# A change to a kernel

A Trainium2 kernel in raw Bass. Each change is traced through the code before it is run; then its result is given, and at the end why.

## The inputs

From the reference program:

~~~python
kernel_name = 'mk_macaron_d1_jaxref_r4_f77b80'
~~~

The reference program's inputs, by name, type and shape:

~~~text
L0_attn_x: float32 [2, 4096, 256]
L0_attn_Wq: float32 [256, 256]
L0_attn_bq: float32 [256]
L0_attn_Wk: float32 [256, 256]
L0_attn_bk: float32 [256]
L0_attn_Wv: float32 [256, 256]
L0_attn_bv: float32 [256]
L0_attn_Wo: float32 [256, 256]
L0_attn_bo: float32 [256]
L0_ffn_mix_kernel: float32 [3, 256]
L0_ffn_W1: float32 [9, 256, 64]
L0_ffn_b1: float32 [9, 64]
L0_ffn_W2: float32 [9, 64, 256]
L0_ffn_b2: float32 [9, 256]
L0_ffn_Wo1: float32 [256, 64]
L0_ffn_bo1: float32 [64]
L0_ffn_Wo2: float32 [64, 9]
L0_ffn_bo2: float32 [9]
L0_ffn_gamma: float32 [256]
L0_ffn_beta: float32 [256]
~~~

## The kernel

This version passes the check below. Parts that the changes do not touch are left out, as marked.

~~~python
import concourse.bass as bass
from concourse import mybir
from contextlib import ExitStack
F32 = mybir.dt.float32
F16 = mybir.dt.float16
BF16 = mybir.dt.bfloat16
ALU = mybir.AluOpType
ACT = mybir.ActivationFunctionType
AX = mybir.AxisListType
P = 128
B, S, D = 2, 4096, 256
NP, DM = 9, 64
DC = D // P
TT = 512
SUB = TT // P
NTT = B * S // TT
# ... lines 17 to 29 left out
STATS, ROWS, MIX, ROUTE, HIDDEN = 6, 5, 3, 2, 1
# ... lines 31 to 37 left out
def macaron(nc, x, Wq, bq, Wk, bk, Wv, bv, Wo, bo, mix, W1, b1, W2, b2, Wo1, bo1, Wo2, bo2,
            gamma, beta, out):
    x1 = nc.dram_tensor("x1_scratch", (B, S, D), F32, kind="Internal").ap()
    x2 = nc.dram_tensor("x2_scratch", (B, S, D), F32, kind="Internal").ap()
# ... lines 42 to 46 left out
    with ctx:
        def sb(name, shape, dt=F32):
            return ctx.enter_context(nc.sbuf_tensor(name, shape, dt))
        def sem(name):
            return ctx.enter_context(nc.semaphore(name))
        def cols(a, at, n):
            return a[:, bass.ds(at, n)]
# ... lines 54 to 75 left out
        off_s = f1.take(8)
        b1_s = f1.take(8)
        X_AT = RING * SUB * TT - NT * SUB * D
        assert f1.at <= X_AT
        X = R1[:, X_AT:]
        N = R3[:, :]
        xm = f2.take(DC * TT)
        xhi = f2.take(XBUF * DC * TT, F16)
        xlo = f2.take(XBUF * DC * TT, F16)
        hb = f2.take(2 * TT)
        mask = f2.take(2 * HC * TT, F16)
        square = f2.take(SUB * D, BF16)
        hm = f2.take((HC + 1) * TT)
        hhi = f2.take(2 * HC * TT, F16)
        hlo = f2.take(2 * HC * TT, F16)
        a1, a2, a3 = Region(R1), Region(R2), Region(R3)
        ring = a1.take(RING * SUB * TT)
        KT_hi = a2.take(DC * S, F16)
        KT_lo = a2.take(DC * S, F16)
        KV_hi = a2.take(S // P * D, F16)
        KV_lo = a2.take(S // P * D, F16)
        q_hi = a3.take(2 * DC * TT, F16)
        q_lo = a3.take(2 * DC * TT, F16)
        pf = a3.take(2 * TT)
        p_hi = a3.take(SUB * TT, F16)
        p_lo = a3.take(SUB * TT, F16)
        U_hi = a3.take(DC * TT, F16)
        U_lo = a3.take(DC * TT, F16)
        xr = a3.take(SUB * D)
# ... lines 105 to 112 stand in the diff
        w1_lo = sb("w1_lo", [P, DC, HC * P], F16)
        w2_hi = sb("w2_hi", [P, HC, D], F16)
        w2_lo = sb("w2_lo", [P, HC, D], F16)
        w2_twice = sb("w2_twice", [P, D], F16)
        wqk_hi = sb("wqk_hi", [P, DC, D], F16)
        wqk_lo = sb("wqk_lo", [P, DC, D], F16)
        wvo_hi = sb("wvo_hi", [P, DC, D + 8], F16)
        wvo_lo = sb("wvo_lo", [P, DC, D + 8], F16)
        wo2 = sb("wo2", [DM + 1, NP])
        b1c = sb("b1c", [P, HC])
        bo1c = sb("bo1c", [DM, 1])
        kmix = sb("kmix", [P, DC, 3])
        gamma_b = sb("gamma_b", [P, D])
        beta_b = sb("beta_b", [P, D])
        bo_b = sb("bo_b", [P, D])
        ident = sb("ident", [P, P])
        ident16 = sb("ident16", [P, P], F16)
        tri = sb("tri", [P, P])
        prio = sb("prio", [P, SUB, NP])
        half = sb("half", [P, SUB])
        th = sb("th", [DM + 1, TT])
        oh = sb("oh", [P, SUB, 2, NP], F16)
        oh_t = sb("oh_t", [2 * NP, TT], F16)
        r_max = sb("r_max", [P, SUB])
        r_eq = sb("r_eq", [P, SUB, NP])
        r_pr = sb("r_pr", [P, SUB, NP])
        r_top = sb("r_top", [P, SUB])
        w2_mean = sb("w2_mean", [P, HC])
# ... lines 141 to 149 left out
        veps = sb("veps", [P, SETS, SUB])
        neg = sb("neg", [P, SETS, SUB])
        shift = sb("shift", [P, SETS, SUB])
        key_rstd = sb("key_rstd", [P, EARLY, SUB])
        key_shift = sb("key_shift", [P, EARLY, SUB])
        PS = ctx.enter_context(nc.psum_tensor("PS", [P, 8, TT], F32))
        H_BANKS = 3
        ps_h, ps_o, ps_n = PS[:, 0:H_BANKS, :], PS[:, 4:6, :], PS[:, 6:8, :]
        ps_route = PS[:, 3, 0:SUB * 16].rearrange("p (u e) -> p u e", u=SUB)[:, :, 0:NP]
        ps_oh = PS[:, 3, TT // 2:].bitcast(F16)
        ps_s, ps_u, ps_x = PS[:, 0:4, :], PS[:, 4:6, :], PS[:, 6:8, :]
        waited = sem("waited")
        weights_in, w2_in, w2_cleared = sem("weights_in"), sem("w2_in"), sem("w2_cleared")
        attention_weights_in = sem("attention_weights_in")
        pool_const, fold_step, folded, woT_psum = sem("pool_const"), sem("fold_step"), sem("folded"), sem("woT_psum")
        fold_sums_done, wqk_hi_done, fold_done = sem("fold_sums_done"), sem("wqk_hi_done"), sem("fold_done")
        woT_done, wqk_psum, wvo_psum = sem("woT_done"), sem("wqk_psum"), sem("wvo_psum")
        x_in = [sem(f"x_in{i}") for i in range(NT)]
        kmix_ready, w1_step, w2_step = sem("kmix_ready"), sem("w1_step"), sem("w2_step")
        w1_ready, w2_ready = sem("w1_ready"), sem("w2_ready")
        n_stat, n_var, n_eps, n_rstd, n_neg, n_shift, n_done = (
            sem("n_" + s) for s in ("stat", "var", "eps", "rstd", "neg", "shift", "done"))
        a_stat, a_var, a_eps, a_rstd, a_neg, a_part, a_shift, a_done = (
            sem("a_" + s) for s in ("stat", "var", "eps", "rstd", "neg", "part", "shift", "done"))
        nT_psum, nT_done, edges_set = sem("nT_psum"), sem("nT_done"), sem("edges_set")
        xa_done, mix_part, mix_done = sem("xa_done"), sem("mix_part"), sem("mix_done")
        xhi_done, xlo_done = sem("xhi_done"), sem("xlo_done")
        h0_psum, h_psum, hb_done, tanh_done = sem("h0_psum"), sem("h_psum"), sem("hb_done"), sem("tanh_done")
# ... lines 178 to 184 stand in the diff
        scaled_done, xb_done, x1_done, stored = sem("scaled_done"), sem("xb_done"), sem("x1_done"), sem("stored")
        last_psum, last_y, last_sq, last_eps = sem("last_psum"), sem("last_y"), sem("last_sq"), sem("last_eps")
        last_rstd, last_scaled, last_added = sem("last_rstd"), sem("last_scaled"), sem("last_added")
        last_stored = [sem(f"last_stored{u}") for u in range(SUB)]
        a_hi, a_lo, aT_psum, aT_hi, aT_lo = sem("a_hi"), sem("a_lo"), sem("aT_psum"), sem("aT_hi"), sem("aT_lo")
        q_psum, q_hi_done, spare_free = sem("q_psum"), sem("q_hi_done"), [sem("spare_free0"), sem("spare_free1")]
        s_psum, abs_done, tri_done, max_done = sem("s_psum"), sem("abs_done"), sem("tri_done"), sem("max_done")
        maxT_psum, maxrow_psum = sem("maxT_psum"), sem("maxrow_psum")
        sub_done, exp_done, phi_done, plo_done = sem("sub_done"), sem("exp_done"), sem("phi_done"), sem("plo_done")
        u_hi_done, wvo_step = sem("u_hi_done"), sem("wvo_step")
        pv_done, u_done, out_psum, rden_done = sem("pv_done"), sem("u_done"), sem("out_psum"), sem("rden_done")
        a_in = sem("a_in")
        f_in = [sem(f"f_in{i}") for i in range(EARLY)]
        f_stat, f_var, f_eps, f_rstd, f_neg, f_shift, f_scaled = (
            sem("f_" + s) for s in ("stat", "var", "eps", "rstd", "neg", "shift", "scaled"))
        a_rows = [sem(f"a_rows{i}") for i in range(EARLY)]
        xr_in, x2_done, x2_stored = sem("xr_in"), sem("x2_done"), sem("x2_stored")
        x2_sums, x1_sums = sem("x2_sums"), sem("x1_sums")
        block = ctx.enter_context(nc.Block())
        W1_LOADS, W2_LOADS, ATTENTION_LOADS = 10, 6, 8
        POOL_CONSTS = NP + 6
        def wait_apart(eng, semaphore, value):
            eng.wait_ge(semaphore, value)
            eng.sem_inc(waited, 1)
        BLOCKS = SUB * NT * (NT + 1) // 2
        def within(eng, value, largest):
            if isinstance(value, int):
                return value
            return eng.snap(nc.s_assert_within(value, 0, largest, skip_runtime_bounds_check_because="loop bounds"))
        def blocks(eng, b, j, m):
            return within(eng, b * BLOCKS + 2 * (j * (j + 1)) + SUB * m, B * BLOCKS)
# ... lines 216 to 239 left out
        def rows4(a):
            return a.rearrange("p (u d) -> p u d", u=SUB)
# ... lines 242 to 277 left out
        def x_rows(t):
            return cols(X, t % NT * SUB * D, SUB * D)
# ... lines 280 to 302 left out
        FIRST_SET = 2
# ... lines 304 to 306 left out
        for ph in range(2):
            for t in turns():
                h_order += [(use(ph, t + HIDDEN), c) for c in range(1, HC)] if on(t + HIDDEN) else []
# ... lines 310 to 323 left out
        def _(sp):
            def load(dst, src, landed, columns=False):
                sp.dma_start(dst, src, allow_slow_non_contiguous=columns).then_inc(landed, 16)
            def load_weights():
# ... lines 328 to 347 left out
                load(beta_b[:, :], beta.partition_broadcast(P), w2_in)
# ... lines 349 to 358 left out
            def ffn(ph, src, dst):
                def load_rows(t):
                    sp.dma_start(rows4(x_rows(t)), dram_tile(src, t)).then_inc(x_in[t % NT], 16)
                def spread(t):
# ... lines 363 to 371 left out
                    if g % MASKS == MASKS - 1:
                        sp.wait_ge(third_cleared, ph + 1)
                    sp.wait_ge(oh_stored, 16 * (g + 1))
                    sp.dma_start(m[DM:P, :, :], there[0:NP:2, :].unsqueeze(0).to_broadcast([DM, HC, TT]))\
                        .then_inc(mask_in[g % MASKS], 16)
                    sp.dma_start(m[0:DM, 1:, :], there[1:NP:2, :].unsqueeze(0).to_broadcast([DM, HC - 1, TT]))\
                        .then_inc(mask_in[g % MASKS], 16)
                    sp.dma_start(m[0:2 * NP, 0, :], there).then_inc(mask_in[g % MASKS], 16)
                def store(t):
# ... lines 381 to 384 left out
                    sp.dma_start(dram_tile(dst, t), rows4(n_rows(t))).then_inc(stored, 16)
# ... lines 386 to 394 left out
                for t in turns():
                    if on(t + ROUTE):
                        spread(t + ROUTE)
                    if ph == 1 and t == -ROUTE:
                        last = B * NT - 1
                        sp.wait_ge(x2_sums, SUB * last + SUB)
                        sp.dma_start(dram_tile(x2_t, last), rows4(xr)).then_inc(x2_stored, 16)
# ... lines 402 to 414 left out
            def load_first(src, i, tiles):
                for t in tiles:
                    sp.dma_start(rows4(rows_in[t]), dram_tile(src, i + t)).then_inc(f_in[t], 16)
            def attention(b):
                def load_keys(t):
                    sp.dma_start(rows4(rows_in[t]), dram_tile(x1_t, b * NT + t)).then_inc(a_in, 16)
                def load_residual(j, rows=xr):
# ... lines 422 to 424 left out
                    sp.dma_start(rows4(rows), dram_tile(x1_t, s)).then_inc(xr_in, 16)
                def store(j, rows=xr):
                    s = b * NT + j
                    sp.wait_ge(x2_sums, SUB * s + SUB)
                    sp.dma_start(dram_tile(x2_t, s), rows4(rows)).then_inc(x2_stored, 16)
# ... lines 430 to 448 left out
                first = (x1_t, (b + 1) * NT) if b + 1 < B else (x2_t, 0)
# ... lines 450 to 457 left out
                if b == B - 1:
                    sp.wait_ge(pv_done, blocks(sp, b, NT - 1, 2) + SUB)
                    for t in range(EARLY, NT):
                        sp.dma_start(rows4(x_rows(t)), dram_tile(x2_t, t)).then_inc(x_in[t % NT], 16)
# ... lines 462 to 465 left out
            for b in range(B):
# ... lines 467 to 472 left out
        def _(pool):
# ... lines 474 to 479 left out
            for e in range(NP):
                g.memset(prio[:, :, e:e + 1], float(NP - e)).then_inc(pool_const, 1)
            pool.wait_ge(pool_const, NP + 4)
            g.affine_select(out=ident[:, :], in_=ident[:, :], compare_op=ALU.not_equal, fill=1.0,
                            base=0, pattern=[[-1, P]], channel_multiplier=1).then_inc(pool_const, 1)
            g.affine_select(out=tri[:, :], in_=tri[:, :], compare_op=ALU.is_ge, fill=MASKED,
                            base=0, pattern=[[1, P]], channel_multiplier=-1).then_inc(pool_const, 1)
            def inverse_root(var_ready, eps_done, rstd_done, i, value, scale=1.0):
                wait_apart(pool, var_ready, value)
                g.tensor_scalar(veps[:, i, :], mv[:, i, :, 1], scale ** -2, EPS * scale ** -2, ALU.mult, ALU.add)\
                    .then_inc(eps_done, 1)
                pool.wait_ge(eps_done, value)
                g.tensor_tensor(rstd[:, i, :], veps[:, i, :], half[:, :], ALU.pow).then_inc(rstd_done, 1)
            def norm_scale(value, i, sems, scale=1.0):
                var_ready, eps_done, rstd_done, neg_done, shift_done = sems
                inverse_root(var_ready, eps_done, rstd_done, i, value, scale)
                g.tensor_scalar(neg[:, i, :], mv[:, i, :, 0], -1.0, None, ALU.mult).then_inc(neg_done, 1)
                wait_apart(pool, neg_done, value)
                pool.wait_ge(rstd_done, value)
                g.tensor_tensor(shift[:, i, :], neg[:, i, :], rstd[:, i, :], ALU.mult).then_inc(shift_done, 1)
            def ffn(ph):
                def result_scale(t):
                    k = use(ph, t)
                    pool.wait_ge(sq_done, k + 1)
                    g.tensor_scalar(y_var[:, :], y_sq[:, :], 1.0 / D, EPS, ALU.mult, ALU.add).then_inc(r_eps, 1)
                    pool.wait_ge(r_eps, k + 1)
                    if k >= 1:
                        pool.wait_ge(scaled_done, k)
# ... lines 508 to 520 stand in the diff
                    g.tensor_tensor(cols(xlo, at, DC * TT), xm, cols(xhi, at, DC * TT), ALU.subtract)\
                        .then_inc(xlo_done, 1)
                def residual_added(t):
                    k = use(ph, t)
                    pool.wait_ge(scaled_done, k + 1)
                    pool.wait_ge(xb_done, 16 * (k + 1))
                    if k >= 1:
                        pool.wait_ge(x1_done, 16 * k)
                    g.dma_start(n_rows(t), x_rows(t), accum_op=ALU.add).then_inc(x1_done, 16)
                def row_scale(u):
                    pool.wait_ge(last_sq, u + 1)
                    g.tensor_scalar(last_var_s[:, u:u + 1], y_sq[:, u:u + 1], 1.0 / D, EPS, ALU.mult, ALU.add)\
                        .then_inc(last_eps, 1)
                    pool.wait_ge(last_eps, u + 1)
                    g.tensor_tensor(last_rstd_s[:, u:u + 1], last_var_s[:, u:u + 1], half[:, u:u + 1], ALU.pow)\
                        .then_inc(last_rstd, 1)
                def turn(t):
                    if on(t - 1) and not by_rows(ph, t - 1):
                        result_scale(t - 1)
                    if t >= 0 and mix_on(ph, t + MIX):
                        mixed_low(t + MIX)
                    if on(t) and (ph == 0 or t < NTT - 1):
                        residual(t)
                    if ph == 1 and t == NTT - 2:
                        residual(NTT - 1)
                    if by_rows(ph, t):
                        row_scale(0)
                        row_scale(1)
                    if on(t - 1) and not by_rows(ph, t - 1) and not left_over(ph, t - 1):
# ... lines 550 to 565 left out
            def attention(b):
                def key_scale(t, i):
# ... lines 568 to 572 left out
                    g.tensor_scalar(shift[:, i, :], shift[:, i, :], XS * BETA, None, ALU.add).then_inc(a_shift, 1)
# ... lines 574 to 585 left out
            def first_scales(n, tiles):
                for t in tiles:
# ... lines 588 to 591 left out
                    g.tensor_scalar(key_shift[:, t, :], shift[:, i, :], XS, XS * BETA, ALU.mult, ALU.add)\
                        .then_inc(f_scaled, 1)
            ffn(0)
            for b in range(B):
# ... lines 596 to 598 left out
        def _(dve):
# ... lines 600 to 615 left out
            def w2_means():
                dve.wait_ge(w2_in, 16 * W2_LOADS)
                v.tensor_reduce(w2_mean[:, :], w2_s.rearrange("p (c d) -> p c d", c=HC), AX.X, ALU.add)\
                    .then_inc(w2_step, 1)
                v.tensor_scalar(gamma_b[:, :], gamma_b[:, :], 0.5, None, ALU.mult)
                v.tensor_scalar(beta_b[:, :], beta_b[:, :], 0.5, None, ALU.mult)
                dve.wait_ge(w2_step, 1)
                v.tensor_scalar(w2_mean[:, :], w2_mean[:, :], -1.0 / D, None, ALU.mult).then_inc(w2_step, 1)
            def w2_centred():
                dve.wait_ge(w2_step, 2)
                for c in range(HC):
                    ins = v.tensor_scalar(cols(w2_s, c * D, D), cols(w2_s, c * D, D), w2_mean[:, c:c + 1], None, ALU.add)
# ... lines 628 to 630 left out
            def w2_lows():
                dve.wait_ge(w2_step, 4)
                v.scalar_tensor_tensor(out=w2l, in0=w2_s, scalar=WS, in1=w2h, op0=ALU.mult, op1=ALU.subtract)\
                    .then_inc(w2_ready, 1)
            def fold_offsets():
# ... lines 636 to 642 left out
                v.scalar_tensor_tensor(out=off_s[:, 0:3 * DC], in0=off_s[:, 0:3 * DC], scalar=-1.0 / D,
                                       in1=bqkv_s[:, 0:3 * DC], op0=ALU.mult, op1=ALU.add).then_inc(fold_step, 1)
            def fold_products():
# ... lines 646 to 651 left out
                for c in range(DC):
                    ins = v.scalar_tensor_tensor(out=wvo_f[:, c, :], in0=bo_b[:, :], scalar=1.0 / (D * BETA),
                                                 in1=PS[:, 6, c * D:(c + 1) * D], op0=ALU.mult, op1=ALU.add)
# ... lines 655 to 677 left out
            def first_moments(n, t):
                if n < B:
# ... lines 680 to 687 left out
            def mixed_before(ph, t, c):
                dve.wait_ge(xa_done, DC * use(ph, t) + c + 1)
                v.scalar_tensor_tensor(out=cols(xm, c * TT, TT), in0=cols(nT, c * NTC + t % NT * TT, TT),
                                       scalar=kmix[:, c, 0:1], in1=cols(xm, c * TT, TT), op0=ALU.mult, op1=ALU.add)\
                    .then_inc(mix_part, 1)
            def mixed_behind(ph, t, c):
# ... lines 694 to 696 left out
                v.scalar_tensor_tensor(out=cols(xm, c * TT, TT), in0=cols(nT, c * NTC + t % NT * TT + 2, TT),
                                       scalar=kmix[:, c, 2:3], in1=cols(xm, c * TT, TT), op0=ALU.mult, op1=ALU.add)\
# ... lines 699 to 710 left out
            def clear_third():
                v.memset(mask_chunk(MASKS - 1, 0)[0:DM, :], 0.0).then_inc(third_cleared, 1)
# ... lines 713 to 723 left out
            def output(s, u, rows=xr):
# ... lines 725 to 730 left out
                v.scalar_tensor_tensor(out=cols(rows, u * D, D), in0=banks[:, u % 2, 0:D],
                                       scalar=rden[:, u:u + 1], in1=cols(rows, u * D, D),
                                       op0=ALU.mult, op1=ALU.add).then_inc(x2_done, 1)
# ... lines 734 to 736 left out
            def ffn(ph):
# ... lines 738 to 744 left out
                def input_sum(t, u):
# ... lines 746 to 750 left out
                    ins = v.bn_stats(st[:, rows_set(ph, t), u, :], cols(x_rows(t), u * D, D))
# ... lines 752 to 763 left out
                def result(t):
                    dve.wait_ge(o_psum, use(ph, t) + 1)
                    v.scalar_tensor_tensor(out=n_rows(t), in0=out_banks(t).rearrange("p a b -> p (a b)"),
                                           scalar=1.0 / (XS * WS), in1=n_rows(t), op0=ALU.mult, op1=ALU.add)\
                        .then_inc(y_done, 1)
                def row_result(t, u):
                    dve.wait_ge(last_psum, u + 1)
                    at = cols(n_rows(t), u * D, D)
                    v.scalar_tensor_tensor(out=at, in0=PS[:, ROW_BANKS[u], 0:D],
                                           scalar=1.0 / (XS * WS), in1=at, op0=ALU.mult, op1=ALU.add)\
                        .then_inc(last_y, 1)
                def row_added(t, u):
# ... lines 776 to 780 left out
                    v.tensor_tensor(at, at, cols(x_rows(t), u * D, D), ALU.add).then_inc(last_added, 1)
                def last_turns(t):
# ... lines 783 to 788 left out
                    dve.wait_ge(xb_done, 16 * (use(ph, t) + 1))
# ... lines 790 to 799 left out
                def route(t, step):
# ... lines 801 to 804 left out
                    if step == 1:
                        dve.wait_ge(route_step, k + 1)
                        v.tensor_tensor(r_eq[:, :, :], ps_route, r_max[:, :].unsqueeze(2).to_broadcast([P, SUB, NP]),
# ... lines 808 to 814 left out
                    if step == 4:
                        dve.wait_ge(route_step, k + 4)
                        v.tensor_tensor(oh[:, :, :, :], r_pr[:, :, :].unsqueeze(2).to_broadcast([P, SUB, 2, NP]),
                                        r_top[:, :].unsqueeze(2).unsqueeze(3).to_broadcast([P, SUB, 2, NP]),
                                        ALU.is_equal).then_inc(oh_done, 1)
                def masked(t, c):
                    g = use(ph, t)
                    at = masked_chunk(t, c)
                    if c in (0, 2) and t >= 1:
                        dve.wait_ge(hlo_done, groups_before(ph, t - 1) + GROUP_OF[c] + 1)
                    if c == LAST and g >= 2:
                        dve.wait_ge(o_psum, g - 1)
                    if c == 0:
                        if g >= 1:
                            dve.wait_ge(pair_done, g)
                        dve.wait_ge(mask_in[g % MASKS], 16 * MASK_LOADS * (g // MASKS + 1))
                        dve.wait_ge(hb_done, g + 1)
                        v.tensor_tensor(at, cols(hb, t % 2 * TT, TT), mask_chunk(g, 0), ALU.mult).then_inc(hm_done, 1)
                    else:
                        dve.wait_ge(h_psum, (HC - 1) * g + c)
                        v.scalar_tensor_tensor(out=at, in0=ps_h[:, h_bank[g, c], :], scalar=b1c[:, c:c + 1],
                                               in1=mask_chunk(g, c), op0=ALU.add, op1=ALU.mult).then_inc(hm_done, 1)
# ... lines 837 to 842 left out
                        c, n = 1, n - 1
                    v.tensor_tensor(chunk(hlo, t, c, n), masked_chunk(t, c, n), chunk(hhi, t, c, n), ALU.subtract)\
                        .then_inc(hlo_done, 1)
                def turn(t):
                    here, choice, mix, last = on(t + HIDDEN), on(t + ROUTE), mix_on(ph, t + MIX), on(t - 1)
                    rows = on(t + STATS) and not early(ph, t + STATS)
                    if last:
                        result(t - 1)
                    if on(t) and not by_rows(ph, t):
                        masked_low(t, 2)
                    if ph == 1 and scaled_late(ph, t - 2):
                        result_scaled(ph, t - 2)
                    if choice:
                        route(t + ROUTE, 0)
                    if mix:
                        mixed_before(ph, t + MIX, 0)
                    if choice:
                        route(t + ROUTE, 1)
                    if mix:
                        mixed_before(ph, t + MIX, 1)
                    if choice:
                        route(t + ROUTE, 2)
                    if mix:
                        mixed_behind(ph, t + MIX, 0)
                    if choice:
                        route(t + ROUTE, 3)
                    if mix:
                        mixed_behind(ph, t + MIX, 1)
                    if choice:
# ... lines 872 to 886 stand in the diff
                    if last and not left_over(ph, t - 1) and not scaled_late(ph, t - 1):
                        result_scaled(ph, t - 1)
                    if here:
                        masked_low(t + HIDDEN, 1)
                        if by_rows(ph, t + HIDDEN):
                            masked_low(t + HIDDEN, 2)
                    for k in first_of(ph, t):
                        first_moments(0, k)
                    if last and ph == 0 and scaled_late(ph, t - 1):
                        result_scaled(ph, t - 1)
                    if rows:
                        if ph == 0:
                            for u in range(SUB):
                                input_sum(t + STATS, u)
                        input_moments(t + STATS)
                    if ph == 0 and t == FOLD:
                        fold_offsets()
                def sums(t):
                    for u in range(SUB):
                        input_sum(t, u)
                    input_moments(t)
                def before(t):
                    for c in range(DC):
                        mixed_before(ph, t, c)
                def behind(t):
                    for c in range(DC):
                        mixed_behind(ph, t, c)
                def choose(t):
                    for step in range(5):
                        route(t, step)
                if ph == 0:
# ... lines 918 to 931 left out
                    dve.wait_ge(w2_ready, 1)
# ... lines 933 to 937 left out
                    masked(0, 0)
                    masked(0, 1)
                    mixed_low(ph, 2)
                    masked(0, 2)
                    masked(0, 3)
                    masked_low(0, 0)
                    masked(0, 4)
                    masked_low(0, 1)
                    sums(5)
                else:
# ... lines 948 to 956 left out
                    masked(0, 0)
                    masked(0, 1)
                    behind(2)
                    choose(1)
                    masked(0, 2)
                    masked(0, 3)
                    mixed_low(ph, 2)
                    masked_low(0, 0)
                    masked(0, 4)
# ... lines 966 to 971 left out
            def attention(b):
# ... lines 973 to 980 left out
                def key_row(t, u, b=b):
# ... lines 982 to 985 left out
                    ins = v.tensor_scalar(cols(rows, u * D, D), cols(rows, u * D, D), key_rstd[:, t, u:u + 1],
                                          key_shift[:, t, u:u + 1], ALU.mult, ALU.add)
# ... lines 988 to 1009 left out
                def score_max(j, m, i, diagonal, before, ring_m):
# ... lines 1011 to 1014 left out
                    if diagonal:
                        v.tensor_tensor(cols(ring, at, P), cols(ring, at, P), tri[:, :], ALU.add)\
                            .then_inc(tri_done, 1)
                        dve.wait_ge(tri_done, SUB * (b * NT + j) + i + 1)
                    if isinstance(m, int) and m == 0 and i == 0:
                        v.tensor_copy(run_max[:, :], cols(ring, at, TT)).then_inc(max_done, 1)
                    else:
                        dve.wait_ge(max_done, n)
                        v.tensor_tensor(run_max[:, lo:], run_max[:, lo:], cols(ring, at, TT - lo), ALU.max)\
                            .then_inc(max_done, 1)
                def shifted(i, diagonal, ring_n):
                    lo = i * P if diagonal else 0
                    at = ring_n + i * TT + lo
                    v.tensor_tensor(cols(ring, at, TT - lo), cols(ring, at, TT - lo), max_row[:, lo:], ALU.subtract)\
                        .then_inc(sub_done, 1)
# ... lines 1030 to 1063 left out
                following = next_keys if b + 1 < B else next_tiles
# ... lines 1065 to 1092 left out
                def step(j):
# ... lines 1094 to 1097 left out
                    v.tensor_reduce(max_col[:, :], rows4(ps_x[:, 0, :]), AX.X, ALU.max).then_inc(spare_free[0], 1)
# ... lines 1099 to 1142 left out
                            maxima = beginning(False)
                        else:
                            maxima = one_by_one(nxt, m + 1, False)
                        group(maxima, (j, m, False), first_pair if is_int(m, 0) else
                              (lambda i: following(m, i)) if last_step(j) else lambda i: None)
                    if more:
                        begun = superblock(nxt, 0, False)
                        group([[x] for x in begun[:2]] + [[], []], None, first)
                    else:
                        weighted_low(j - 1)
                    over_pairs(dve, j, pair)
                    if is_int(j, 1):
                        group(beginning(False), (j, j - 1, False), last_pair)
                    elif has_o(j):
                        group(one_by_one(nxt, j, False) if more else [], (j, j - 1, False), last_pair)
                    if is_int(j, 0):
                        group(beginning(True), (j, j, True), diagonal, shifted_ahead=True)
                    else:
                        group(one_by_one(nxt, nxt, True) if more else [], (j, j, True), diagonal)
                if b == 0:
                    key_lows(0)
                    key_lows(1)
                    result_scaled(0, NTT - 2)
                    for c in range(DC):
                        q_low(0, c)
                    key_lows(2)
                    key_rows(3)
                    for c in range(DC):
                        q_low(1, c)
                    key_rows(4)
                    result_scaled(0, NTT - 1)
                    group(one_by_one(0, 0, True), None, lambda i: None)
                    key_lows(3)
                    rows_low(0)
                    key_lows(4)
                else:
                    maxima = superblock(0, 0, True)
                    weighted_low(-1)
                    for i in range(2):
                        score_max(*maxima[i])
                    output(s_last, 0)
                    output(s_last, 1)
                    score_max(*maxima[2])
                    score_max(*maxima[3])
                    key_rows(AHEAD_KEYS + 1)
                    output(s_last, 2)
                    output(s_last, 3)
                    rows_low(0)
                    for c in range(DC):
                        keyT_low(AHEAD_KEYS, c, LATE_BANK)
                    for c in range(DC):
                        keyT_low(AHEAD_KEYS + 1, c, LATE_BANK)
                    for u in range(SUB):
                        output_sums(s_last, u, xr)
                over_steps(dve, step)
            ffn(0)
            for b in range(B):
                attention(b)
            ffn(1)
        @block.scalar
        def _(act):
            a = nc.scalar
            act.sem_inc(abs_done, SUB)
            nT_v = nT.rearrange("p (c s) -> p c s", c=DC)
            def normalised(ph, t):
                g, i = use(ph, t), rows_set(ph, t)
                if early(ph, t):
                    act.wait_ge(f_shift, B * EARLY + t + 1)
                    act.wait_ge(f_in[t], 16 * (B + 1))
                else:
                    act.wait_ge(n_shift, counted(ph, t) + 1)
                if ph == 1 and not early(ph, t):
                    act.wait_ge(x_in[t % NT], 16 * loads(ph, t))
                if t >= NT:
                    act.wait_ge(stored, 16 * (g - NT + 1))
                elif ph == 1 and t == EARLY:
                    act.wait_ge(x2_stored, 16 * NTT + 1)
                for u in range(SUB):
                    ins = a.activation(cols(n_rows(t), u * D, D), cols(x_rows(t), u * D, D), ACT.Identity,
                                       bias=shift[:, i, u:u + 1], scale=rstd[:, i, u:u + 1])
                ins.then_inc(n_done, 1)
            def transposed(ph, t):
                act.wait_ge(nT_psum, use(ph, t) + 1)
                a.activation(nT_v[:, :, bass.ds(t % NT * TT + 1, TT)], ps_n, ACT.Copy).then_inc(nT_done, 1)
# ... lines 1227 to 1261 left out
            def ffn(ph):
                def scores(t):
                    g = use(ph, t)
                    h = ps_h[:, h_bank[g, 0], :]
                    act.wait_ge(h0_psum, g + 1)
                    if g >= 1:
                        act.wait_ge(route_psum, g)
                    a.activation(th[0:DM, :], h[0:DM, :], ACT.Tanh, bias=bo1c[:, :], scale=1.0 / (XS * WS))\
                        .then_inc(tanh_done, 1)
                    if g >= 2:
                        act.wait_ge(hm_done, HC * (g - 2) + 1)
                    a.activation(cols(hb, t % 2 * TT, TT)[DM:P, :], h[DM:P, :], ACT.Identity, bias=b1c[DM:P, 0:1])\
                        .then_inc(hb_done, 1)
# ... lines 1275 to 1280 left out
                def pair_weights():
                    act.wait_ge(w2_ready, 1)
# ... lines 1283 to 1290 left out
                    act.wait_ge(hm_done, HC * g + c + n)
                    a.activation(chunk(hhi, t, c, n), masked_chunk(t, c, n), ACT.Copy).then_inc(hhi_done, 1)
                    if i == 0:
                        a.activation(chunk(hlo, t, 0)[DM:P, :], masked_chunk(t, 0)[DM:P, :], ACT.Copy).then_inc(pair_done, 1)
                def fold_sums(parts):
                    act.wait_ge(attention_weights_in, 16 * ATTENTION_LOADS)
                    for i in parts:
                        ins = a.activation(cols(wqkv_s, i * D, D), cols(wqkv_s, i * D, D), ACT.Copy,
                                           accum_out=off_s[:, i:i + 1])
                    ins.then_inc(fold_sums_done, 1)
                def fold_centred():
                    act.wait_ge(fold_step, 2)
                    for i in range(3 * DC):
                        ins = a.activation(cols(wqkv_s, i * D, D), cols(wqkv_s, i * D, D), ACT.Identity,
                                           bias=off_s[:, i:i + 1])
                    ins.then_inc(folded, 1)
                def fold_woT():
                    act.wait_ge(woT_psum, 1)
                    a.activation(wo_t, PS[:, 6, :], ACT.Copy).then_inc(woT_done, 1)
                def fold_wqk_high():
                    act.wait_ge(wqk_psum, 1)
                    a.activation(wqk_hi[:, :, :].rearrange("p c d -> p (c d)"), PS[:, 7, :], ACT.Copy, scale=WS)\
                        .then_inc(wqk_hi_done, 1)
                def fold(t):
                    if t == FOLD - 1:
                        fold_sums(range(2))
                    if t == FOLD:
                        fold_sums(range(2, 3 * DC))
                    if t == FOLD + 2:
# ... lines 1320 to 1326 stand in the diff
                    if ph == 0 and t == NTT - 1:
                        first_key_rows(0)
                        first_key_rows(1)
                    if last and by_rows(ph, t - 1):
                        row_squares(t - 1)
                    elif last and not (ph == 0 and t == NTT):
                        squares(ph, t - 1)
                    if rows_on(ph, t + ROWS):
                        normalised(ph, t + ROWS)
                    if ph == 0 and t == FOLD + 2:
                        fold_centred()
                        fold_woT()
                    if mix:
                        x_high(ph, t + MIX)
                    if choice:
                        one_hot(t + ROUTE)
                    if here:
                        masked_high(t + HIDDEN, 0)
                        masked_high(t + HIDDEN, 1)
                        masked_high(t + HIDDEN, 2)
                    if rows_on(ph, t + ROWS):
                        transposed(ph, t + ROWS)
                    if ph == 0:
                        fold(t)
                if ph == 0:
                    normalised(ph, 0)
                    normalised(ph, 1)
                    transposed(ph, 0)
                    act.wait_ge(kmix_ready, 1)
                    middle(ph, 0)
                    transposed(ph, 1)
                    x_high(ph, 0)
                    normalised(ph, 2)
                    middle(ph, 1)
                    act.wait_ge(w1_ready, 1)
                    scores(0)
                    transposed(ph, 2)
                    normalised(ph, 3)
                else:
                    middle(ph, 1)
# ... lines 1367 to 1374 stand in the diff
                transposed(ph, 3)
                middle(ph, 2)
                scores(1)
                normalised(ph, 4)
                if ph == 0:
                    one_hot(1)
                    x_high(ph, 2)
                else:
                    x_high(ph, 2)
                    one_hot(1)
                if ph == 0:
# ... lines 1386 to 1393 stand in the diff
                def key_row(t, u, b=b):
                    rows = rows_in[t]
                    if u == 0:
                        act.wait_ge(f_scaled, b * EARLY + t + 1)
                        act.wait_ge(f_in[t], 16 * (b + 1))
                    ins = a.activation(cols(rows, u * D, D), cols(rows, u * D, D), ACT.Identity,
                                       bias=key_shift[:, t, u:u + 1], scale=key_rstd[:, t, u:u + 1])
                    if u == SUB - 1:
                        ins.then_inc(a_rows[t], 1)
                def key_rows(t):
                    rows = rows_in[t if isinstance(t, int) else NT - 1]
                    first = isinstance(t, int) and t < EARLY
                    if first:
                        act.wait_ge(f_scaled, b * EARLY + t + 1)
                        scales, shifts, done = key_rstd[:, t, :], key_shift[:, t, :], a_rows[t]
                    else:
                        act.wait_ge(a_shift, b * (NT - EARLY) + t - EARLY + 1)
                        scales, shifts, done = rstd[:, FIRST_SET, :], shift[:, FIRST_SET, :], a_done
                    for u in range(SUB):
                        ins = a.activation(cols(rows, u * D, D), cols(rows, u * D, D), ACT.Identity,
                                           bias=shifts[:, u:u + 1], scale=scales[:, u:u + 1])
                    ins.then_inc(done, 1)
                def key_high(t):
                    rows_wait(act, b, t)
                    a.activation(cols(KV_hi, t * SUB * D, SUB * D), rows_in[t if isinstance(t, int) else NT - 1],
                                 ACT.Copy).then_inc(a_hi, 1)
                def keyT_high(t, c, bank, b=b):
                    act.wait_ge(aT_psum, DC * (b * NT + t) + c + 1)
                    a.activation(cols(KT_hi, c * S + t * TT, TT), PS[:, bank + c, :], ACT.Copy)\
# ... lines 1423 to 1438 left out
                def probability(i, diagonal, before, ring_n):
# ... lines 1440 to 1443 left out
                    act.wait_ge(sub_done, k + 1)
# ... lines 1445 to 1482 left out
                def next_tiles(m, i):
                    if m == 3 and i == 0:
                        normalised(1, 0)
                    if m == 4 and i == 0:
                        normalised(1, 1)
# ... lines 1488 to 1495 left out
                following = next_keys if b + 1 < B else next_tiles
                def step(j):
                    more, more2 = has_next(j, 1), has_next(j, 2)
                    def maxima():
                        act.wait_ge(maxrow_psum, b * NT + j + 1)
                        a.activation(max_row[:, :], ps_x[:, 1, :], ACT.Copy, bias=-P_LOG).then_inc(spare_free[1], 1)
# ... lines 1502 to 1569 left out
                if b == B - 1:
                    weighted(NT - 1)
            ffn(0)
            for b in range(B):
# ... lines 1574 to 1576 left out
        def _(pe):
# ... lines 1578 to 1615 left out
            def transposed(ph, t):
                g = use(ph, t)
                pe.wait_ge(n_done, g + 1)
                if g >= 1:
                    pe.wait_ge(nT_done, g)
                for c in range(DC):
                    ins = transpose_rows(ps_n[:, c, :], n_rows(t), c)
                ins.then_inc(nT_psum, 1)
# ... lines 1624 to 1661 left out
            def ffn(ph):
# ... lines 1663 to 1667 left out
                def choice(t):
# ... lines 1669 to 1718 left out
                def turn(t):
# ... lines 1720 to 1722 left out
                    here, second, choose = on(t), on(t + HIDDEN), on(t + ROUTE)
                    if ph == 0 and t == 0:
                        pe.wait_ge(w2_ready, 1)
# ... lines 1726 to 1728 left out
                    if second:
                        hidden(ph, t + HIDDEN, 1)
                    if here:
                        path(t, 0)
                    if second:
                        hidden(ph, t + HIDDEN, 2)
                    if here:
                        path(t, 1)
                    if choose:
                        choice(t + ROUTE)
                    if second:
                        hidden(ph, t + HIDDEN, 3)
                    if here:
                        path(t, 2)
                    if second:
                        hidden(ph, t + HIDDEN, 4)
                    if here:
# ... lines 1746 to 1754 left out
                    if here:
                        path(t, 4)
                if ph == 0:
# ... lines 1758 to 1763 left out
                    choice(0)
                else:
                    hidden(ph, 0, 0)
                    route(0)
                    for u in range(2):
                        output(NTT - 1, B * SPARE, u)
                    choice(0)
                    for u in range(2, SUB):
                        output(NTT - 1, B * SPARE, u)
# ... lines 1773 to 1782 left out
                choice(1)
# ... lines 1784 to 1788 left out
            def attention(b):
# ... lines 1790 to 1801 left out
                def scores(before, m, i, q, diagonal):
                    lo = i * P if diagonal else 0
                    pe.wait_ge(abs_done, before + i + 1)
                    at = m * TT + i * P
                    split_product(ps_s[:, i, lo:],
                                  [((cols(KT_hi, d * S + at, P), cols(KT_lo, d * S + at, P)),
                                    (cols(q_hi, q + lo + d * TT, TT - lo), cols(q_lo, q + lo + d * TT, TT - lo)))
                                   for d in range(DC)], True, True).then_inc(s_psum, 1)
# ... lines 1810 to 1819 left out
                def group(score, value, beside):
# ... lines 1821 to 1828 left out
                    for i in range(SUB):
                        if score:
                            scores(s_before, score[1], i, q, score[2])
# ... lines 1832 to 1834 left out
                def next_keys(m, i):
                    if m == 3 and i < DC:
                        pe.wait_ge(abs_done, (b + 1) * BLOCKS + SUB)
# ... lines 1838 to 1857 left out
                following = next_keys if b + 1 < B else next_tiles
                def step(j):
# ... lines 1860 to 1867 left out
                    for u in range(SUB):
                        ins = t_.transpose(ps_x[:, 0, u * P:(u + 1) * P], run_max[:, u * P:(u + 1) * P], ident[:, :])
                    ins.then_inc(maxT_psum, 1)
                    def max_row_back():
# ... lines 1872 to 1875 left out
                        for u in range(SUB):
                            ins = t_.transpose(ps_x[:, 1, u * P:(u + 1) * P], max_col[:, u:u + 1].to_broadcast([P, P]),
# ... lines 1878 to 1977 left out
            for b in range(B):
# ... lines 1979 to 1983 left out
def kernel(**inputs):
# ... lines 1985 to 1993 left out
    out = nc.dram_tensor("out_0", (B, S, D), F32, kind="ExternalOutput").ap()
# ... lines 1995 to 1997 left out
~~~

## The check

Each version is built for the chip and then run in the instruction-level simulator with its race detector on. The run must end, and the outputs must be finite and agree with the reference within bounds. A version can fail by a data race, a semaphore race, a deadlock, NaN or inf, wrong values, a read of memory that it has not written, or a refusal by the build. The simulator fills memory that was never written with NaN and refuses most reads of bytes that still belong to an earlier tile.

## Change 1, to the kernel above

~~~diff
--- before.py
+++ after.py
@@ -105,8 +105,9 @@
         rows_in = [cols(X, i * SUB * D, SUB * D) for i in range(EARLY)]
         rows_in += [a3.take(SUB * D)] * (NT - EARLY)
         xr_beside = rows_in[NT - 1]
-        run_max = sb("run_max", [P, TT])
-        max_row = sb("max_row", [P, TT])
+        maxima_rows = sb("maxima_rows", [P, 2 * TT])
+        run_max, max_row = cols(maxima_rows, 0, TT), cols(maxima_rows, TT, TT)
+        shifts = maxima_rows[:, :]
         max_col = sb("max_col", [P, SUB])
         rden = sb("rden", [P, SUB])
         w1_hi = sb("w1_hi", [P, DC, HC * P], F16)
@@ -178,7 +179,7 @@
         route_psum, route_step, oh_done = sem("route_psum"), sem("route_step"), sem("oh_done")
         ohT_psum, ohT_done, oh_stored, mask_in = sem("ohT_psum"), sem("ohT_done"), sem("oh_stored"), [sem(f"mask_in{i}") for i in range(MASKS)]
         hm_done, hhi_done, hlo_done = sem("hm_done"), sem("hhi_done"), sem("hlo_done")
-        third_cleared = sem("third_cleared")
+        third_cleared, shifts_set = sem("third_cleared"), sem("shifts_set")
         pair_done, w2_paired = sem("pair_done"), sem("w2_paired")
         o_psum, y_done, sq_done, r_eps, r_rstd = (sem("o_psum"), sem("y_done"), sem("sq_done"), sem("r_eps"),
                                                   sem("r_rstd"))
@@ -508,13 +509,18 @@
                     g.tensor_tensor(y_rstd[:, :], y_var[:, :], half[:, :], ALU.pow).then_inc(r_rstd, 1)
                 def residual(t):
                     k = use(ph, t)
-                    if ph == 0 and t == 0:
-                        pool.wait_ge(w2_ready, 1)
+                    if t == 0:
+                        if ph == 0:
+                            pool.wait_ge(w2_ready, 1)
+                        else:
+                            pool.wait_ge(sub_done, B * BLOCKS)
+                        g.dma_start(rows4(shifts), beta_b[:, :].unsqueeze(1).to_broadcast([P, SUB, D]))\
+                            .then_inc(shifts_set, 16)
+                        pool.wait_ge(shifts_set, 16 * (ph + 1))
                     pool.wait_ge(n_done, k + 1)
                     if k >= 1:
                         pool.wait_ge(xb_done, 16 * k)
-                    g.dma_start(rows4(x_rows(t)), beta_b[:, :].unsqueeze(1).to_broadcast([P, SUB, D]),
-                                accum_op=ALU.add).then_inc(xb_done, 16)
+                    g.dma_start(x_rows(t), shifts, accum_op=ALU.add).then_inc(xb_done, 16)
                 def mixed_low(t):
                     at = use(ph, t) % XBUF * DC * TT
                     pool.wait_ge(xhi_done, use(ph, t) + 1)
@@ -872,15 +878,14 @@
                         route(t + ROUTE, 4)
                     if here:
                         masked(t + HIDDEN, 0)
+                    if here:
+                        masked(t + HIDDEN, 1)
+                        masked(t + HIDDEN, 2)
+                        masked(t + HIDDEN, 3)
                     if ph == 0 and t == FOLD + 3:
                         fold_products()
-                    if here:
-                        masked(t + HIDDEN, 1)
                     if ph == 0 and t >= 2 and (t - 2) % NT < EARLY:
                         added_sums(t - 2)
-                    if here:
-                        masked(t + HIDDEN, 2)
-                        masked(t + HIDDEN, 3)
                     if here:
                         masked_low(t + HIDDEN, 0)
                         masked(t + HIDDEN, 4)
@@ -1320,7 +1325,7 @@
                         fold_wqk_high()
                 def turn(t):
                     here, choice, mix, last = on(t + HIDDEN), on(t + ROUTE), mix_on(ph, t + MIX), on(t - 1)
-                    if choice:
+                    if choice and t > 0:
                         scores(t + ROUTE)
                     if mix:
                         middle(ph, t + MIX)
@@ -1367,8 +1372,8 @@
                     scores(0)
                     normalised(ph, 2)
                     one_hot(0)
+                    normalised(ph, 3)
                     transposed(ph, 2)
-                    normalised(ph, 3)
                 if ph == 0:
                     one_hot(0)
                 x_high(ph, 1)
@@ -1386,8 +1391,9 @@
                     pair_weights()
                 masked_high(0, 0)
                 masked_high(0, 1)
+                transposed(ph, 4)
+                scores(2)
                 masked_high(0, 2)
-                transposed(ph, 4)
                 for t in range(NTT + 1):
                     turn(t)
             def attention(b):
~~~

### Trace

1. The hunks in order:
 - SBUF: `run_max` and `max_row` become the halves of `maxima_rows` [128, 1024], and `shifts` names the whole tensor.
 - Semaphore `shifts_set` is added.
 - Pool `residual`: at t == 0 of each phase a DMA fills `shifts` from `beta_b`. Every residual DMA then accumulates `shifts` into `x_rows(t)`. The phase 1 fill waits `sub_done` >= B * BLOCKS.
 - DVE `turn`: `masked` chunks 1, 2 and 3 move ahead of `fold_products` and `added_sums`.
 - ACT `turn`: `scores(t + ROUTE)` is skipped at t = 0.
 - ACT phase 1 prologue: `normalised(ph, 3)` precedes `transposed(ph, 2)`.
 - ACT prologue: `transposed(ph, 4)` and `scores(2)` precede `masked_high(0, 2)`.

2. Shapes. 2 * TT = 1024 and SUB * D = 4 * 256 = 1024, so `rows4(shifts)` is [128, 4, 256] and matches the broadcast of `beta_b`. `x_rows(t)` is also [128, 1024]. The accumulating DMA is issued from GpSimd, where the Trainium skill's DMA page places accumulation, and both sides are fp32. `run_max[:, lo:]` and `max_row[:, lo:]` slice a 512-column view, so the indices hold. SBUF size does not grow.

3. First fill. Does `beta_b` hold its halved value? `w2_means` halves it on DVE, and the fill waits `w2_ready` >= 1, raised by the later DVE instruction in `w2_lows`. The removed code relied on the same increment. The fill raises `shifts_set` to 16 and Pool waits 16 before the first use, so the DMA-after-DMA read is covered by a full completion count. In phase 1 the target is 32. Closed.

4. Phase 1 refill. NT = 8, so BLOCKS = 4 * 8 * 9 / 2 = 144 and B * BLOCKS = 288. `shifted` raises `sub_done` once for each of the 144 blocks of a batch, so 288 is the last read of `max_row`. The `run_max` writes, the PE transposes that read it and the ACT write of `max_row` all precede that subtraction through `max_done`, `maxT_psum`, `maxrow_psum` and `spare_free[1]`. No Pool instruction after this wait feeds attention, so no cycle arises. The refill is safe against attention.

5. ACT prologue. `scores(2)` in phase 0 waits `h0_psum` >= 3, `route_psum` >= 2 and `hm_done` >= 1. In phase 1, g = 18 and the last is HC * 16 + 1, the first masked chunk of that phase. Can PE need `masked_high(0, 2)` before it provides hidden chunk (2, 0)? In PE turn 0, `choice(2)` stands before `path(0, 2)` and needs the one-hot of tile 2, hence `scores(2)`. Hidden (2, 0) therefore comes before the late paths. DVE reaches `masked(0, 4)` after `masked_low(0, 0)`, which needs only the first high group. No cycle. Tile 2 is scored once, since `t > 0` removes the repeat.

6. Phase 1 swap. `normalised(1, 3)` writes slot 3 of R3, floats 3072 to 4095. The layout is q_hi 1024, q_lo 1024, pf 1024, then p_hi, so the slot covers p_hi. Could PE still be reading p_hi? ACT ends attention with `weighted(NT - 1)`, which evacuates the weighted sums, so it follows the last value products. Its exact wait is left out. The tile's `f_shift` and `f_in` waits are unchanged. Nothing printed makes them depend on `transposed(1, 2)`.

7. DVE move. `masked(t + 1, 1..3)` need hidden chunks 1 to 3, which PE issues before its left-out lines near the bank 6 work, where `fold_products` would release the bank. The mask wait stays in chunk 0. ACT `normalised(t + 5)` needs the store of tile t - 3, whose sums DVE took in turn t - 1. The later `added_sums(t - 2)` is not a condition for these chunks. This closes.

8. Other boundary of the alias: the phase 0 residual DMAs read `shifts`, and attention 0 then overwrites it. Which wait separates the last read from the first write? Residual 15 is issued in Pool turn 15 after `n_done` >= 16 and `xb_done` >= 240, and finishes with `xb_done` = 256. Before the change its source was `beta_b`, which attention does not overwrite.

9. The first attention write is `v.tensor_copy(run_max[:, :], cols(ring, at, TT)).then_inc(max_done, 1)`, reached in `group(one_by_one(0, 0, True), ...)` right after `result_scaled(0, NTT - 1)`. The scaling needs the reciprocal root of tile 15. Pool produces that in turn 16, after issuing residual 15 but with no wait for 256. Issue is not completion: the skill's DMA page says only the full semaphore count shows that a DMA has landed.

10. Who waits for 256? `residual_added(15)` on Pool does, and it first waits `scaled_done` >= 16, the very DVE instruction in front of the group. It raises `x1_done` to 256, which concerns tile 15 of batch 1. The first scores of batch 0 use query tile 0 and key tile 0, so neither PE nor ACT needs tile 15. `added_sums` is called for tiles with t % 8 < EARLY. EARLY is not printed, but `key_rows(4)` ahead of late keys suggests 5, leaving out tile 15. The ACT write of `max_row` follows the same scores and adds no wait of its own.

11. Could a ring slot over `x_rows(15)` force the wait? X lies at the end of R1 and slot 7 is its last part, while the early keys in X are still needed after this group. The first ring slot likely lies elsewhere. The DVE, ACT and PE waits around the group are partly left out, so an incidental order remains possible.

12. Weighing: the prologue moves, the DVE move and the phase 1 refill close. The riskiest access is residual 15's DMA read of `shifts` beside the DVE write of `run_max` at the start of attention 0. In time the DMA is likely finished, yet no printed wait orders the two, and the diff adds one only on the phase 1 side. The forecast is a data race, with real room for an unprinted ordering.

Verdict before the run: it fails with a data race (chance of passing: 45 in 100).

### Result

The version failed with a data race.

~~~text
RaceCondition: Single-core race (core 0)
WRITE(maxima_rows) without proper synchronization with prior op READ(maxima_rows) that updates xb_done to 256, but this WRITE only waited on xb_done >= 240. The prior op is SDMA packets on SWDGE queue 0 (qPoolDynamic) engines 0,1,2,3,4,5,6,7,8,9,10,11,12,13,14,15 (#30 on engine 0).
Prior Instruction I-1114 :  PL DMACopy wait:S[xb_done]>=240 out=[dt.float32@R1_set+19456:[[20480, 128], [1, 1024]]] in=[dt.float32@maxima_rows_set:[[1024, 128], [1, 1024]]] queue=qPoolDynamic mode=Copy oob_is_err=True cce_op=AluOpType.add single_packet=False ant_dge_precooked=False  update:S[xb_done]+=16
Current Instruction I-2890 : DVE TensorCopy wait:S[tri_done]>=1 out=[dt.float32@maxima_rows_set:[[1024, 128], [1, 512]]] in=[dt.float32@R1_set:[[20480, 128], [1, 512]]]  update:S[max_done]++1
~~~

## Trying a fix

Steps 9 and 10 found this: I-1114 is residual 15, reading `maxima_rows` and raising `xb_done` to 256; I-2890 is the `tensor_copy` into `run_max`, covered only to 240. DVE must wait for 16 * NTT before its first group, which also orders ACT's `max_row` write.

~~~diff
--- before.py
+++ after.py
@@ -1177,4 +1177,5 @@
                     key_rows(4)
                     result_scaled(0, NTT - 1)
+                    dve.wait_ge(xb_done, 16 * NTT)
                     group(one_by_one(0, 0, True), None, lambda i: None)
                     key_lows(3)
~~~

The wait counts all sixteen phase 0 residuals. Pool issues residual 15 before the root that `result_scaled(0, NTT - 1)` needs, so no cycle should arise. Phase 1 increments follow `sub_done` >= 288, hence follow this wait, and the second fill inherits the order too. The remaining risk is a fault in the phase 1 prologue, whose reordering the first message may have hidden; the printed waits there appear to close. Chance of passing: 86 in 100.

The patched version passed the check.

The run confirms that the added wait orders the `maxima_rows` pair and that no later fault shows; the patched version was not run on a chip. It cures the fault and gives up the overlap of residual 15 with DVE's first group. "DVE must wait" before that group is too strong: a separate tensor for `shifts` would also remove the fault, if SBUF has room for it, which the printed lines do not settle. That Pool issues residual 15 before the root rests partly on left-out lines. The prologue moves were not tested alone.

## Why change 1 failed

The deciding rule is on the Trainium skill's DMA page: only the full semaphore count shows that a DMA has finished. Before the change the residual DMAs read `beta_b`, a tensor that attention does not overwrite, so `run_max` could be written freely. A chip has the same gap: if the DMA were still reading, score maxima would be added to tile 15. How often that happens is not known.

The trace in hindsight. Steps 8 to 10 decided it and hold: the alias, the last residual DMA's completion, and the DVE copy that no wait orders after it. The recounts hold too: 4 * 8 * 9 / 2 = 144 blocks, 288 over both batches, 32 for the second fill, and `hm_done` >= 1 at g = 2.

The result settles the doubts of steps 10 and 11: no unprinted wait covered the pair, and the message shows the ring copy starting at offset 0 of R1. Step 10 guessed EARLY. Steps 5, 6, 7, 9 and 11 leaned on lines left out, namely the PE prologue, the wait behind `weighted(NT - 1)`, the PE lines near bank 6, the waits in `result_scaled`, and the ring placement. The patched version keeps those moves and passes.

To carry over. When a DMA source is moved into a buffer that a later phase reuses, check both directions: the refill against the old readers, and the last DMA's full completion count against the next phase's first write. A wait before the next DMA in the chain does not cover the last one.
